# A change to a kernel

A Trainium2 kernel in Tile for eight cores. Each change is traced through the code before it is run; then its result is given, and at the end why.

## The inputs

From the reference program:

~~~python
kernel_name = 'mk_seq_postln_d2_jaxref_r4_4921a9'
~~~

The reference program's inputs, by name, type and shape, before any split over the cores:

~~~text
L0_attn_x: bfloat16 [8, 512, 256]
L0_attn_conv_w: bfloat16 [3, 256, 4]
L0_attn_conv_b: bfloat16 [3, 256]
L0_attn_wr_w: bfloat16 [3, 256, 256]
L0_attn_wr_b: bfloat16 [3, 256]
L0_attn_wi_w: bfloat16 [3, 256, 256]
L0_attn_wi_b: bfloat16 [3, 256]
L0_attn_log_a: bfloat16 [3, 256]
L0_attn_wo_w: bfloat16 [3, 256, 256]
L0_attn_norm_w: bfloat16 [3, 256]
L0_attn_norm_out_w: bfloat16 [256]
L0_ffn_Wg: bfloat16 [256, 8]
L0_ffn_W1: bfloat16 [8, 256, 512]
L0_ffn_W2: bfloat16 [8, 512, 256]
L1_attn_Wq: bfloat16 [256, 256]
L1_attn_Wk: bfloat16 [256, 256]
L1_attn_Wv: bfloat16 [256, 256]
L1_attn_rel_table: bfloat16 [511, 16]
L1_attn_gamma: bfloat16 [256]
L1_attn_beta: bfloat16 [256]
L1_ffn_router_w: bfloat16 [256, 16]
L1_ffn_router_b: bfloat16 [16]
L1_ffn_w1: bfloat16 [16, 256, 512]
L1_ffn_b1: bfloat16 [16, 512]
L1_ffn_w2: bfloat16 [16, 512, 256]
L1_ffn_b2: bfloat16 [16, 256]
~~~

## The kernel

This version passes the check below. Parts that the changes do not touch are left out, as marked.

~~~python
import math
from concourse import mybir
import concourse.bass as bass
AF = mybir.ActivationFunctionType
OP = mybir.AluOpType
AX = mybir.AxisListType
F32 = mybir.dt.float32
F32R = mybir.dt.float32r
BF16 = mybir.dt.bfloat16
RG = [list(range(8))]
LNEXP = "natural_log_exp_and_others"
TANH = "exp_and_others"
GELU = "gelu_and_others"
N_ITER = 10
CN = 256
def input_shard_spec():
    return {"L0_attn_x": (("core_a", "core_b", "hbm"), None, None)}
def kernel(tc, ins, outs):
    nc = tc.nc
    with nc.allow_low_precision(reason="bf16 data path with fp32 accumulation"):
        _kernel(nc, tc, ins, outs)
def _kernel(nc, tc, ins, outs):
    V, S, G, T = nc.vector, nc.scalar, nc.gpsimd, nc.tensor
    out = outs[0]
    cpool_cm = tc.sbuf_pool(name="const", bufs=1)
    cp = cpool_cm.__enter__()
# ... lines 27 to 32 left out
    ACT_, DVE_ = mybir.EngineType.Activation, mybir.EngineType.DVE
    order_cm = tc.manual_schedule(engines={ACT_, DVE_, mybir.EngineType.PE, mybir.EngineType.Pool})
    order_cm.__enter__()
    def bank(name, tag, bufs, shape=(128, 2, CN), dt=F32):
        return ps.tile(list(shape), dt, name=name, tag=tag, bufs=bufs)
    def setup_bank(name, shape, dt=F32):
        return ps.tile(list(shape), dt, name=name, tag="y", bufs=2)
    rows = lp.tile([128, 128], BF16, name="rows")
    V.memset(rows[:], 0.0)
    ident = cp.tile([128, 128], F32, name="ident")
    G.memset(ident[:], 0.0)
    G.affine_select(out=ident[:], in_=ident[:], compare_op=OP.not_equal, fill=1.0, base=0,
                    pattern=[[-1, 128]], channel_multiplier=1)
    identb = cp.tile([128, 128], BF16, name="identb")
    V.tensor_copy(identb[:], ident[:])
    identr = lp.tile([128, 128], F32R, name="identr")
    V.tensor_copy(identr[:], ident[:])
    xt_tok = lp.tile([128, 4, 256], BF16, name="xt_tok")
    nc.sync.dma_start(out=xt_tok[:], in_=ins["L0_attn_x"][0].rearrange("(t p) d -> p t d", p=128))
    cwr = lp.tile([6, 512], BF16, name="cwr")
    nc.sync.dma_start(out=cwr[:], in_=ins["L0_attn_conv_w"][:, :, :].flatten().rearrange("(r q) -> r q", q=512))
    voff = {}
    def load_rows(eng, n, r0, k):
        src = ins[n][:, :].flatten() if len(ins[n].shape) == 2 else ins[n][:]
        eng.dma_start(out=rows[r0:r0 + k, :], in_=src.rearrange("(r p) -> r p", p=128))
        voff[n] = r0
# ... lines 59 to 62 left out
    NR = 32
    wraw = {}
    def load_w(l, n):
        t = lp.tile([128, 2, 256], BF16, name=f"raw_{n}{l}")
        nc.sync.dma_start(out=t[:], in_=ins[f"L0_attn_{n}_w"][l].rearrange("(t p) i -> p t i", p=128))
        wraw[n, l] = t
# ... lines 69 to 76 left out
    wg = cp.tile([128, 2, 8], BF16, name="wg")
    nc.sync.dma_start(out=wg[:], in_=ins["L0_ffn_Wg"][:, :].rearrange("(t p) e -> p t e", p=128))
    w1a = wap.tile([128, 8, 2, 512], BF16, name="w1a")
    w2a = wap.tile([128, 8, 4, 256], BF16, name="w2a")
    wqkv = {}
    for n in ("q", "k", "v"):
        t = cp.tile([128, 2, 256], BF16, name=f"w{n}")
        nc.sync.dma_start(out=t[:], in_=ins[f"L1_attn_W{n}"][:, :].rearrange("(t p) i -> p t i", p=128))
        wqkv[n] = t
    rel = cp.tile([128, 4, 16], BF16, name="rel")
# ... lines 87 to 89 left out
    gb_row = cp.tile([1, 2, 256], BF16, name="gb_row")
    nc.sync.dma_start(out=gb_row[:, 0, :], in_=ins["L1_attn_gamma"][:].rearrange("(o d) -> o d", o=1))
    nc.sync.dma_start(out=gb_row[:, 1, :], in_=ins["L1_attn_beta"][:].rearrange("(o d) -> o d", o=1))
    rtw = cp.tile([128, 2, 16], BF16, name="rtw")
    nc.sync.dma_start(out=rtw[:], in_=ins["L1_ffn_router_w"][:, :].rearrange("(t p) e -> p t e", p=128))
    rtb = cp.tile([1, 16], BF16, name="rtb")
    nc.sync.dma_start(out=rtb[:], in_=ins["L1_ffn_router_b"][:].rearrange("(o d) -> o d", o=1))
    b1r = cp.tile([64, 128], BF16, name="b1r")
    nc.sync.dma_start(out=b1r[:], in_=ins["L1_ffn_b1"][:, :].flatten().rearrange("(r p) -> r p", p=128))
    b2r = cp.tile([128, 256], BF16, name="b2r")
# ... lines 100 to 105 left out
    cst = cp.tile([128, 8], F32, name="cst")
# ... lines 107 to 109 left out
    iot_i = lp.tile([128, 512], mybir.dt.int32, name="iot_i")
    G.iota(iot_i[:], pattern=[[1, 512]], base=1, channel_multiplier=0)
    iot = lp.tile([128, 512], F32, name="iot")
# ... lines 113 to 115 left out
    for l in range(3):
        st_["xs", l] = lp.tile([128, 2, 516], F32R, name=f"xs{l}")
        V.memset(st_["xs", l][:, :, 0:4].bitcast(F32), 0.0)
    xs = st_["xs", 0]
    L = lp.tile([128, 2, 513], F32, name="L")
    V.memset(L[:, :, 0:1], 0.0)
    xT = lp.tile([128, 2, 512], F32, name="xT")
# ... lines 123 to 125 left out
    cw = cp.tile([128, 4, 6], F32, name="cw")
    V.tensor_copy(cw[:], cwp[:, :, 0:6])
    diag = lp.tile([128, 24, 128], F32R, name="diag")
    def mk_diag(l, eng):
        for k in range(4):
            for d in range(2):
                eng.tensor_scalar(diag[:, (l * 4 + k) * 2 + d, :], ident[:], cw[:, k, l * 2 + d:l * 2 + d + 1], None, OP.mult)
# ... lines 133 to 140 left out
    def mk_wT(l, n, eng):
        t = lp.tile([128, 2, 256], F32R, name=f"T_{n}{l}")
        pt = setup_bank(f"wtp_{n}{l}", (128, 2, 256), BF16)
        for it in range(2):
            for ot in range(2):
                T.transpose(pt[:, it, ot * 128:(ot + 1) * 128], wraw[n, l][:, ot, it * 128:(it + 1) * 128], identb[:])
        if eng is S:
            S.copy(t[:], pt[:])
        else:
            V.tensor_copy(t[:], pt[:])
        wT[n, l] = t
    vp = setup_bank("vp", (128, 128), BF16)
    T.transpose(vp[:, :NR], rows[0:NR, :], identb[0:NR, 0:NR])
    vec = cp.tile([128, NR], F32, name="vec")
    V.tensor_copy(vec[:], vp[:, :NR])
    rowsr = lp.tile([128, 128], F32R, name="rowsr")
# ... lines 157 to 159 left out
    c4 = cp.tile([128, 6], F32, name="c4")
    c4b = cp.tile([128, 6], F32, name="c4b")
    c8 = cp.tile([128, 6], F32, name="c8")
    nc4 = cp.tile([128, 6], F32, name="nc4")
    rfl = cp.tile([128, 6], F32, name="rfl")
# ... lines 165 to 180 left out
    clampT = lp.tile([128, 6, 512], F32, name="clampT")
    def mk_clamp(i):
        G.tensor_scalar(clampT[:, i, :], iot[:], nc4[:, i:i + 1], -80.0, OP.mult, OP.add)
    ones_d = cp.tile([128, 128], F32R, name="ones_d")
    onesf = cp.tile([128, 128], F32, name="onesf")
    onesb = cp.tile([128, 128], BF16, name="onesb")
    w2n = lp.tile([128, 2, 128], F32R, name="w2n")
    eps_d = lp.tile([128, 128], F32R, name="eps_d")
    nwo = cp.tile([128, 2], F32, name="nwo")
# ... lines 190 to 192 left out
    def setup_rms():
        nw2 = cp.tile([128, 2], F32, name="nw2")
        G.tensor_tensor(nw2[:], vec[:, onw + 4:onw + 6], vec[:, onw + 4:onw + 6], OP.mult)
        G.tensor_tensor(nwo[:], vec[:, onw + 4:onw + 6], vec[:, ow:ow + 2], OP.mult)
        for d in range(2):
            G.tensor_scalar(w2n[:, d, :], onesf[:], nw2[:, d:d + 1], None, OP.mult)
        G.tensor_scalar(eps_d[:], onesf[:], 1e-6, None, OP.mult)
    def bias_mm(p, key, i):
        for d in range(2):
            T.matmul(p[:, d, :], lhsT=rowsr[:], rhs=identr[:, voff[key] + i + d:voff[key] + i + d + 1].to_broadcast([128, CN]),
                     start=(d == 0), stop=False, skip_group_check=True)
    def warm(src, n):
        for _ in range(n):
            T.matmul(st_["junk"][:, 1, :], lhsT=ones_d[:], rhs=src.bitcast(F32R), start=True, stop=True, skip_group_check=True)
    def conv_bias(l, c):
        xc = bank(f"xc{l}{c}", "xc", 2)
        bias_mm(xc, "L0_attn_conv_b", l * 2)
        st_["xc", l, c] = xc
    def conv(l, c, ds=(0, 1)):
        xc, xs = st_["xc", l, c], st_["xs", l]
        for d in ds:
            for k in range(4):
                T.matmul(xc[:, d, :], lhsT=diag[:, (l * 4 + k) * 2 + d, :], rhs=xs[:, d, 1 + k + c * CN:1 + k + c * CN + CN],
                         start=False, stop=(k == 3), skip_group_check=True)
    def evac(l, c, eng):
        xcr = lp.tile([128, 2, CN], F32R, name=f"xcr{l}{c}", tag="xcr", bufs=2)
        if eng is S:
            S.copy(xcr[:], st_["xc", l, c][:])
        else:
            V.tensor_copy(xcr[:], st_["xc", l, c][:])
        st_["xcr", l, c] = xcr
    def gate_bias(l, c, n):
        p = bank(f"{n}{l}{c}", "g", 3)
        bias_mm(p, "L0_attn_" + n + "_b", l * 2)
        st_["p" + n, l, c] = p
    def gate_mm(l, c, n):
        xcr, p = st_["xcr", l, c], st_["p" + n, l, c]
        for m in range(2):
            for k in range(2):
                T.matmul(p[:, m, :], lhsT=wT[n, l][:, k, m * 128:(m + 1) * 128], rhs=xcr[:, k, :], start=False, stop=(k == 1),
                         skip_group_check=True)
    def gate_act(l, c, n):
        r = lp.tile([128, 2, CN], F32, name=f"s{n}{l}{c}", tag="s" + n, bufs=2)
        S.activation(r[:], st_["p" + n, l, c][:], AF.Tanh, scale=0.5)
        st_[n, l, c] = r
    def log_scan(l, c, n=0):
        u = lp.tile([128, 2, CN], F32, name=f"u{l}{c}", tag="u", bufs=2)
# ... lines 240 to 247 left out
        df = lp.tile([128, 2, CN], F32, name=f"df{l}{c}", tag="df", bufs=2)
# ... lines 249 to 251 left out
    def decay2(l, c):
        a2 = lp.tile([128, 2, CN], F32, name=f"a2{l}{c}", tag="a2", bufs=2)
        for d in range(2):
            ci = l * 2 + d
            S.activation(a2[:, d, :], st_["u", l, c][:, d, :], AF.Exp, scale=2.0, bias=c8[:, ci:ci + 1])
        st_["a2", l, c] = a2
    def clip(l, c):
        a2 = st_["a2", l, c]
        V.tensor_scalar(a2[:], a2[:], 1.0, -1e-6, OP.subtract, OP.min)
    def gated(l, c):
        V.scalar_tensor_tensor(st_["wi", l, c][:], st_["wi", l, c][:], 1.0, st_["xc", l, c][:], OP.add, OP.mult)
    def root(l, c):
        a2 = st_["a2", l, c]
        S.activation(a2[:], a2[:], AF.Ln, scale=-1.0)
        S.activation(a2[:], a2[:], AF.Exp, scale=0.5, bias=c_lnh)
    def decay1(l, c):
        df = st_["df", l, c]
        for d in range(2):
            ci = l * 2 + d
            S.activation(df[:, d, :], df[:, d, :], AF.Exp, bias=c4[:, ci:ci + 1])
    def product(l, c):
        gi = st_["wi", l, c]
        V.tensor_tensor(gi[:], gi[:], st_["a2", l, c][:], OP.mult)
    def scan(l, c):
        if c == 0:
            st_["h", l] = lp.tile([128, 2, 512], F32R, name=f"h{l}", tag="h", bufs=1)
        h = st_["h", l]
        o0 = c * CN
        for d in range(2):
            init = 0.0 if c == 0 else h[:, d, o0 - 1:o0].bitcast(F32)
            V.tensor_tensor_scan(h[:, d, o0:o0 + CN], st_["df", l, c][:, d, :], st_["wi", l, c][:, d, :], init, OP.mult, OP.add)
    def out_proj(l, c):
        h = st_["h", l]
        o0 = c * CN
        y = bank(f"y{l}{c}", "y", 2)
        for m in range(2):
            for k in range(2):
                T.matmul(y[:, m, :], lhsT=wT["wo", l][:, k, m * 128:(m + 1) * 128], rhs=h[:, k, o0:o0 + CN], start=(k == 0), stop=(k == 1))
        st_["y", l, c] = y
    def rms(l, c):
        y = st_["y", l, c]
        sq = lp.tile([128, 2, CN], F32R, name=f"sq{l}{c}", tag="sq", bufs=2)
# ... lines 294 to 303 left out
        r = lp.tile([128, CN], F32, name=f"rstd{l}{c}", tag="rstd", bufs=2)
# ... lines 305 to 307 left out
    def normed(l, c):
        for d in range(2):
            V.scalar_tensor_tensor(st_["xs", l + 1][:, d, 4 + c * CN:4 + (c + 1) * CN], st_["y", l, c][:, d, :],
                                   vec[:, onw + l * 2 + d:onw + l * 2 + d + 1], st_["r", l, c][:], OP.mult, OP.mult)
    def consts_a():
        pass
    def consts_b():
        mod_i = lp.tile([128, 128], mybir.dt.int32, name="mod_i")
        G.iota(mod_i[:], pattern=[[1, 128]], base=128, channel_multiplier=-1)
        V.tensor_single_scalar(mod_i[:], mod_i[:], 7, op=OP.bitwise_and)
        same = cp.tile([128, 128], BF16, name="same")
        samef = lp.tile([128, 128], F32, name="samef")
        V.tensor_copy(samef[:], mod_i[:])
        V.tensor_single_scalar(same[:], samef[:], 0.0, op=OP.is_equal)
        jrow = cp.tile([128, N_ITER + 1, 3], F32, name="jrow")
# ... lines 323 to 327 left out
    mk_clamp(0)
# ... lines 329 to 343 left out
    for l in range(3):
# ... lines 345 to 382 left out
        if l == 0:
            for i in range(2, 6):
                mk_clamp(i)
            setup_rms()
        elif l == 1:
            for d in range(2):
                G.tensor_copy(xT[:, d, :], st_["xs", 0][:, d, 4:516].bitcast(F32))
        if l < 2:
# ... lines 391 to 393 left out
            conv(l + 1, 0)
            S.preload_act_table_set(TANH)
            if l == 0:
                consts_b()
# ... lines 398 to 406 left out
    x1 = lp.tile([128, 2, 512], F32, name="x1")
    x1b = cp.tile([128, 2, 512], BF16, name="x1b")
    def perm_out(ap, c):
        v_ = ap.rearrange("p d (qb qa) -> p d qa qb", qb=16)[:, :, c * 16:(c + 1) * 16, ::-1]
        return v_
    def perm_in(ap):
        return ap.rearrange("p d (qa qb) -> p d qa qb", qb=16)
    vv, mms, vrs = [], [], []
    for c in range(2):
        y, r = st_["y", 2, c], st_["r", 2, c]
        v = lp.tile([128, 2, CN], F32, name=f"v1{c}", tag="swr", bufs=2)
        vsq = lp.tile([128, 2, CN], F32R, name=f"v1sq{c}", tag="sq", bufs=2)
# ... lines 419 to 431 left out
    for c in range(2):
        v, mm = vv[c], mms[c]
        var = lp.tile([128, CN], F32, name=f"var1{c}", tag="var", bufs=2)
# ... lines 435 to 445 left out
    x1l = cp.tile([128, 2, 512], BF16, name="x1l")
# ... lines 447 to 451 left out
    order_cm = tc.manual_schedule(engines={ACT_, mybir.EngineType.PE})
# ... lines 453 to 457 left out
    w1b = wp.tile([128, 16, 2, 512], BF16, name="w1b")
    w2b = wp.tile([128, 16, 4, 256], BF16, name="w2b")
    m0_cm = tc.sbuf_pool(name="m0", bufs=1)
    mp = m0_cm.__enter__()
    p0_cm = tc.psum_pool(name="ps1", bufs=1, reuse_waits="tile")
    p0 = p0_cm.__enter__()
    def small(name, shape, dt=F32):
        return p0.tile(list(shape), dt, name=name, tag="s", bufs=2)
    def big(name, shape):
        return p0.tile(list(shape), F32, name=name, tag="b", bufs=3)
    Y = mp.tile([128, 8, 4, 256], BF16, name="Y")
    hms = {}
    def ffn1(e):
        hm = mp.tile([128, 4, 512], BF16, name=f"hm{e}", tag="hm", bufs=3)
        for f2 in range(2):
            p = big(f"h{e}{f2}", (128, 2, 512))
            for f in range(2):
                for k in range(2):
                    T.matmul(p[:, f, :], lhsT=w1a[:, e, k, (f2 * 2 + f) * 128:(f2 * 2 + f + 1) * 128], rhs=x1b[:, k, :],
                             start=(k == 0), stop=(k == 1))
                    yield
            S.activation(hm[:, f2 * 2:f2 * 2 + 2, :], p[:], AF.Gelu)
        hms[e] = hm
    def ffn2(e):
        p = big(f"y{e}", (128, 4, 256))
        for t in range(4):
            for f in range(4):
                T.matmul(p[:, t, :], lhsT=hms[e][:, f, t * 128:(t + 1) * 128], rhs=w2a[:, e, f, :], start=(f == 0), stop=(f == 3))
                if f % 2:
                    yield
        S.copy(Y[:, e], p[:])
    def ffn_all():
        for e in range(8):
            yield from ffn1(e)
            if e > 0:
                yield from ffn2(e - 1)
    ffn_it = ffn_all()
    def pump(n):
        for _ in range(n):
            if next(ffn_it, 0) == 0:
                return
    lg = small("lg", (128, 4, 8))
    def logits(xx, first):
        for k in range(2):
            for t in range(4):
                T.matmul(lg[:, t, :], lhsT=xx[:, k, t * 128:(t + 1) * 128], rhs=wg[:, k, :], start=(first and k == 0 and t == 0),
                         stop=(not first and k == 1), skip_group_check=True)
    logits(x1b, True)
    pump(3)
    logits(x1l, False)
    sm = mp.tile([128, 4, 4], F32, name="sm")
    pr = mp.tile([128, 4, 8], F32, name="pr")
    pw = mp.tile([128, 4, 8], F32, name="pw")
    qrt = mp.tile([128, 4], F32, name="qrt")
    G.memset(qrt[:], -0.25)
    V.tensor_reduce(sm[:, 0, :], lg[:], axis=AX.X, op=OP.max)
    V.tensor_tensor(pw[:], lg[:], sm[:, 0, :].unsqueeze(2).to_broadcast([128, 4, 8]), OP.subtract)
    S.activation(pr[:], pw[:], AF.Exp)
    S.activation(pw[:], pw[:], AF.Exp, scale=0.25)
    S.preload_act_table_set(GELU)
    V.tensor_reduce(sm[:, 1, :], pr[:], axis=AX.X, op=OP.add)
    G.tensor_tensor(sm[:, 3, :], sm[:, 1, :], qrt[:], OP.pow)
    V.reciprocal(sm[:, 2, :], sm[:, 1, :])
    V.tensor_tensor(pr[:], pr[:], sm[:, 2, :].unsqueeze(2).to_broadcast([128, 4, 8]), OP.mult)
    V.tensor_tensor(pw[:], pw[:], sm[:, 3, :].unsqueeze(2).to_broadcast([128, 4, 8]), OP.mult)
    allp = mp.tile([128, 8, 32], F32, name="allp")
# ... lines 524 to 530 left out
    b1 = cp.tile([128, 64], F32, name="b1")
# ... lines 532 to 534 left out
    gbt = cp.tile([128, 2, 256], F32, name="gbt")
    V.tensor_copy(gbt[:], gbp[:].rearrange("p (t d) -> p t d", t=2))
    wpad = {}
    for n in ("q", "k"):
        t = cp.tile([128, 2, 16, 32], BF16, name=f"wpad{n}")
# ... lines 540 to 542 left out
    relr = mp.tile([128, 4, 16], BF16, name="relr")
# ... lines 544 to 547 left out
    vext = mp.tile([16, 1056], BF16, name="vext")
# ... lines 549 to 551 left out
    vscr = nc.dram_tensor("vscr", [16, 1056], BF16)
    nc.gpsimd.dma_start(out=vscr[:, :], in_=vext[:])
    wb = cp.tile([128, 4, 992], BF16, name="wb")
    for kt in range(4):
        nc.gpsimd.dma_start(out=wb[:, kt, :], in_=bass.AP(vscr, 4 * kt * 1056 + 31, [[1056, 4], [-1, 32], [1, 992]]))
    kones = cp.tile([128, 1], F32, name="kones")
# ... lines 558 to 560 left out
    blk = cp.tile([128, 4, 16], BF16, name="blk")
# ... lines 562 to 564 left out
    sel = cp.tile([128, 3, 128], BF16, name="sel")
    G.tensor_copy(sel[:], identb[:, 0:3].unsqueeze(2).to_broadcast([128, 3, 128]))
    pump(4)
    same, jrow = st_["sc"]
    pT = mp.tile([128, 256], F32, name="pT")
# ... lines 570 to 578 left out
    lo = mp.tile([128, 1], F32, name="lo")
    V.memset(lo[:], 0.0)
    thr = mp.tile([128, 3], F32, name="thr")
    V.tensor_copy(thr[:], jrow[:, 0, :])
    base = mp.tile([128, 3], F32, name="base")
    V.tensor_copy(base[:], jrow[:, 1, :])
    junk = mp.tile([128, 256], BF16, name="junk")
    junk3 = mp.tile([128, 3], F32, name="junk3")
    cnt = mp.tile([128, 3], BF16, name="cnt")
    nn = mp.tile([128, 1], F32, name="nn")
# ... lines 589 to 601 left out
    thb = mp.tile([128, 128], F32, name="thb")
# ... lines 603 to 606 left out
    gt = mp.tile([128, 4, 8], F32, name="gt")
    pm = mp.tile([128, 4, 8], F32, name="pm")
# ... lines 609 to 612 left out
    V.tensor_tensor(gt[:], pr[:], sm[:, 0, :].unsqueeze(2).to_broadcast([128, 4, 8]), OP.mult)
    V.tensor_tensor(pm[:], pm[:], gt[:], OP.add)
    V.tensor_reduce(sm[:, 1, :], pm[:], axis=AX.X, op=OP.max)
    V.tensor_tensor(gt[:], pm[:], sm[:, 1, :].unsqueeze(2).to_broadcast([128, 4, 8]), OP.is_ge)
    gtb = mp.tile([128, 4, 8], F32, name="gtb")
    V.tensor_tensor(gtb[:], gt[:], pm[:], OP.mult)
    x2t = cp.tile([128, 4, 256], BF16, name="x2t")
    x2 = cp.tile([128, 2, 512], BF16, name="x2")
    dg = mp.tile([128, 4, 7, 128], BF16, name="dg")
    v2 = mp.tile([128, 4, 256], F32, name="v2")
    st = mp.tile([128, 4, 6], F32, name="st0")
    mv = mp.tile([128, 4, 2], F32, name="mv0")
    rs = mp.tile([128, 4, 1], F32, name="rs0")
    mhalf = cp.tile([128, 2], F32, name="mhalf")
    G.memset(mhalf[:], -0.5)
    pump(1000)
    acc = big("acc", (128, 4, 256))
    for t in range(4):
        for d in range(2):
            T.matmul(acc[:, t, d * 128:(d + 1) * 128], lhsT=x1b[:, d, t * 128:(t + 1) * 128], rhs=identb[:],
                     start=(t % 2 == 0 and d == 0), stop=False, skip_group_check=True)
    for e in range(7):
        for t in range(4):
            if e < 5:
                V.tensor_scalar(dg[:, t, e, :], identb[:], gtb[:, t, e:e + 1], None, OP.mult)
            else:
                S.activation(dg[:, t, e, :], identb[:], AF.Copy, scale=gtb[:, t, e:e + 1])
    for e in range(7):
        for t in range(4):
            T.matmul(acc[:, t, :], lhsT=dg[:, t, e, :], rhs=Y[:, e, t, :], start=False, stop=(e == 6), skip_group_check=True)
    y7 = [p0.tile([128, 256], F32, name=f"y7{t}", tag=("s", "b", "b", "s")[t], bufs=(2, 3, 3, 2)[t]) for t in range(4)]
    for t in range(4):
        for f in range(4):
            T.matmul(y7[t][:], lhsT=hms[7][:, f, t * 128:(t + 1) * 128], rhs=w2a[:, 7, f, :], start=(f == 0), stop=(f == 3))
    for t in range(4):
        S.copy(v2[:, t, :], acc[:, t, :])
    S.preload_act_table_set(LNEXP)
    def ln2(t):
        V.scalar_tensor_tensor(v2[:, t, :], y7[t][:], gtb[:, t, 7:8], v2[:, t, :], OP.mult, OP.add)
        V.bn_stats(st[:, t, :], v2[:, t, :])
        V.bn_aggr(mv[:, t, :], st[:, t, :])
        G.tensor_scalar(rs[:, t, :], mv[:, t, 1:2], 1e-5, None, OP.add)
        G.tensor_tensor(rs[:, t, :], rs[:, t, :], mhalf[:, 0:1], OP.pow)
    def tr2(t):
        V.tensor_scalar(x2t[:, t, :], v2[:, t, :], mv[:, t, 0:1], rs[:, t, 0:1], OP.subtract, OP.mult)
        p = p0.tile([128, 256], BF16, name=f"x2p{t}", tag="b", bufs=3)
        for d in range(2):
            T.transpose(p[:, d * 128:(d + 1) * 128], x2t[:, t, d * 128:(d + 1) * 128], identb[:])
        S.copy(x2[:, :, t * 128:(t + 1) * 128], p[:].rearrange("p (d q) -> p d q", d=2))
    def warm2(n):
        for _ in range(n):
            T.matmul(wj[:], lhsT=onesb[:], rhs=x1b[:, 0, 0:256], start=True, stop=True)
    wj = small("wj", (128, 256))
    for t in range(4):
        ln2(t)
    warm2(20)
    for t in range(4):
        tr2(t)
        warm2((3, 3, 3, 5)[t])
    p0_cm.__exit__(None, None, None)
    m0_cm.__exit__(None, None, None)
    wa_cm.__exit__(None, None, None)
    at_cm = tc.sbuf_pool(name="at", bufs=1)
    ap = at_cm.__enter__()
    p1_cm = tc.psum_pool(name="ps2", bufs=1, reuse_waits="tile")
    p1 = p1_cm.__enter__()
    def one(name, shape, dt=F32):
        return cur["pool"].tile(list(shape), dt, name=name, tag="o", bufs=2)
    def two(name, shape=(128, 4, 256)):
        return cur["pool"].tile(list(shape), F32, name=name, tag="st", bufs=cur["nst"])
    cur = {"pool": p1, "nst": 3}
    Q = [ap.tile([128, 512], BF16, name=f"Q{g}") for g in range(4)]
    K = [ap.tile([128, 512], BF16, name=f"K{g}") for g in range(4)]
    Vt = ap.tile([128, 4, 16, 17], BF16, name="Vt")
    G.memset(Vt[:, :, :, 16:17], 1.0)
    P = {}
    sq = [ap.tile([128, 512], BF16, name=f"sqk{i}") for i in range(8)]
    def qk_mm(p, n, g):
        for k in range(2):
            T.matmul(p, lhsT=wpad[n][:, k, g * 4:(g + 1) * 4, :].rearrange("p h c -> p (h c)"), rhs=x2[:, k, :],
                     start=(k == 0), stop=(k == 1))
    def qk(g):
        if g < 3:
            p = two(f"qk{g}", (128, 2, 512))
            pq, pk = p[:, 0, :], p[:, 1, :]
        else:
            pq, pk = one(f"q{g}", (128, 512))[:], one(f"k{g}", (128, 512))[:]
        qk_mm(pq, "q", g)
        qk_mm(pk, "k", g)
        V.tensor_scalar(K[g][:], pk, kones[:, 0:1], None, OP.add)
        if g < 2:
            S.copy(Q[g][:], pq)
        else:
            V.tensor_copy(Q[g][:], pq)
    def sqs(g):
        for i, n in enumerate((Q[g], K[g])):
            (G if i == 1 and g < 3 else V).tensor_tensor(sq[g * 2 + i][:], n[:], n[:], OP.mult)
    def new_P(h, g):
        P[h, g] = ap.tile([128, 4, 4, 256], BF16, name=f"P{h}{g}", tag="P", bufs=4)
    def scores(h, g, i):
        jp, kp = i % 2, i // 2
        p = two(f"st{h}{g}{i}")
        for kk in range(2):
            for jj in range(2):
                j, k = jp * 2 + jj, kp * 2 + kk
                T.matmul(p[:, jj * 2 + kk, :], lhsT=K[g][j * 32:j * 32 + 17, k * 128:(k + 1) * 128],
                         rhs=Q[g][j * 32:j * 32 + 17, h * 256:(h + 1) * 256], start=True, stop=True, tile_position=(j * 32, 0))
        S.activation(P[h, g][:, jp * 2:jp * 2 + 2, kp * 2:kp * 2 + 2, :], p[:].rearrange("p (j k) q -> p j k q", j=2), AF.Exp, scale=1.0 / 16)
    oo = [ap.tile([128, 2, 256], F32, name=f"oo{h}") for h in range(2)]
    ob = [ap.tile([128, 2, 256], BF16, name=f"ob{h}") for h in range(2)]
    opp = {}
    def pv(h, g, j, t):
        if (h, g) not in opp:
            opp[h, g] = one(f"op{h}{g}", (128, 2, 4, 17))
        op = opp[h, g]
        for k in range(4):
            T.matmul(op[:, t, j, :], lhsT=P[h, g][:, j, k, t * 128:(t + 1) * 128], rhs=Vt[:, k, g * 4 + j, :],
                     start=(k == 0), stop=(k == 3))
        if (j, t) == (3, 1):
            rc = ap.tile([128, 2, 4], F32, name=f"rc{h}{g}", tag="rc", bufs=2)
            V.reciprocal(rc[:], op[:, :, :, 16])
            ov = oo[h][:, :, g * 64:(g + 1) * 64]
            V.tensor_tensor(ov.rearrange("p t (j c) -> p t j c", c=16), op[:, :, :, 0:16],
                            rc[:].unsqueeze(3).to_broadcast([128, 2, 4, 16]), OP.mult)
            V.tensor_tensor(ov, ov, ob[h][:, :, g * 64:(g + 1) * 64], OP.add)
    def bias_part(h, p, ss):
        pf = p[:].rearrange("p t h c -> p (t h) c")
        for s_ in ss:
            c0 = 32 * (8 * h + s_)
            if s_ < 4:
                o_, r_ = pf[:, s_, :], lambda k: Vt[:, k, s_, 0:16]
            elif s_ < 16:
                o_, r_ = pf[:, s_:s_ + 13:12, :], lambda k: Vt[:, k, s_ - 4:s_ + 1:4, 0:16][:, ::-1, :]
            else:
                o_, r_ = pf[:, s_ + 12, :], lambda k: Vt[:, k, s_ - 4, 0:16]
            for k in range(4):
                T.matmul(o_, lhsT=wb[:, k, c0:c0 + 128], rhs=r_(k), start=(k == 0), stop=(k == 3))
    def vproj(t):
        p = one(f"vp{t}", (128, 256))
        for k in range(2):
            T.matmul(p[:], lhsT=x2[:, k, t * 128:(t + 1) * 128], rhs=wqkv["v"][:, k, :], start=(k == 0), stop=(k == 1))
        V.tensor_copy(Vt[:, t, :, 0:16], p[:].rearrange("p (h c) -> p h c", c=16))
    def bias_out(h):
        V.tensor_copy(ob[h][:], bp[h][:].rearrange("p t h c -> p t (h c)"))
    for g in range(3):
        new_P(0, g)
# ... lines 759 to 761 left out
    scores(0, 0, 1)
# ... lines 763 to 777 left out
    def norms(g):
        for i in range(2):
            T.matmul(nq[i][:], lhsT=blk[:, g, :], rhs=sq[g * 2 + i][:], start=(g == 0), stop=(g == 3))
# ... lines 781 to 786 left out
    nm = ap.tile([16, 4], F32, name="nm")
# ... lines 788 to 790 left out
    nmb = ap.tile([16, 1], BF16, name="nmb")
    V.tensor_single_scalar(nmb[:], nm[:, 2:3], 3600.0 * 256.0, op=OP.is_le)
    scores(0, 2, 2)
    scores(0, 2, 3)
    bp = {0: one("bp0", (128, 2, 16, 16))}
    bias_part(0, bp[0], range(20))
    fp = one("fp", (1, 1))
    T.matmul(fp[:], lhsT=nmb[:], rhs=onesb[0:16, 0:1], start=True, stop=True)
    flag = ap.tile([1, 1], mybir.dt.int32, name="flag")
    V.tensor_copy(flag[:], fp[:])
    bias_out(0)
    xb = ap.tile([128, 4, 256], F32, name="xb")
    for t in range(4):
        G.tensor_tensor(xb[:, t, :], x2t[:, t, :], gbt[:, 1, :], OP.add)
    safe = nc.values_load(flag[0:1, 0:1], min_val=0, max_val=16)
    with tc.If(safe < 16, preferred_fallthrough_block=False):
        mpad = ap.tile([128, 4, 128], BF16, name="mpad")
        mx = ap.tile([128, 4, 4], F32, name="mx")
        for g in range(4):
            V.memset(mpad[:], 0.0)
            for t in range(4):
                for j in range(4):
                    p = two(f"s{g}{t}{j}", (128, 512))
                    T.matmul(p[:], lhsT=Q[g][j * 32:j * 32 + 16, t * 128:(t + 1) * 128], rhs=K[g][j * 32:j * 32 + 16, :],
                             start=True, stop=True, tile_position=(j * 32, 0))
                    V.tensor_reduce(mx[:, t, j:j + 1], p[:], axis=AX.X, op=OP.max)
                V.tensor_single_scalar(mpad[:, t, 16:128:32], mx[:, t, :], -1.0, op=OP.mult)
            p = one(f"mt{g}", (128, 512), BF16)
            for t in range(4):
                T.transpose(p[:, t * 128:(t + 1) * 128], mpad[:, t, :], identb[:])
            V.tensor_tensor(Q[g][:], Q[g][:], p[:], OP.add)
        for g in range(3):
            for k in range(4):
                scores(0, g, k)
    x3 = [ap.tile([128, 2, 256], BF16, name=f"x3{h}") for h in range(2)]
    x3T = [cp.tile([128, 2, 256], BF16, name=f"x3T{h}") for h in range(2)]
    st = [ap.tile([128, 2, 6], F32, name=f"st{h}") for h in range(2)]
    mv = [ap.tile([128, 2, 2], F32, name=f"mv{h}") for h in range(2)]
    rs = [ap.tile([128, 2], F32, name=f"rs{h}") for h in range(2)]
    def stats(src, h, eps):
        for t in range(2):
            V.bn_stats(st[h][:, t, :], src[:, t, :])
            V.bn_aggr(mv[h][:, t, :], st[h][:, t, :])
        G.tensor_scalar(rs[h][:], mv[h][:, :, 1], eps, None, OP.add)
        G.tensor_tensor(rs[h][:], rs[h][:], mhalf[:], OP.pow)
    def ln_a(h):
        stats(oo[h], h, 1e-3)
    def ln_b(h):
        o_ = oo[h]
        for t in range(2):
            V.scalar_tensor_tensor(o_[:, t, :], o_[:, t, :], mv[h][:, t, 0:1], gbt[:, 0, :], OP.subtract, OP.mult)
            V.scalar_tensor_tensor(o_[:, t, :], o_[:, t, :], rs[h][:, t:t + 1], xb[:, h * 2 + t, :], OP.mult, OP.add)
        stats(o_, h, 1e-5)
    def ln_c(h):
        o_ = oo[h]
        for t in range(2):
            V.tensor_scalar(x3[h][:, t, :], o_[:, t, :], mv[h][:, t, 0:1], rs[h][:, t:t + 1], OP.subtract, OP.mult)
    def tr3(h):
        for t in range(2):
            p = one(f"x3t{h}{t}", (128, 256), BF16)
            for d in range(2):
                T.transpose(p[:, d * 128:(d + 1) * 128], x3[h][:, t, d * 128:(d + 1) * 128], identb[:])
            V.tensor_copy(x3T[h][:, :, t * 128:(t + 1) * 128], p[:].rearrange("p (d q) -> p d q", d=2))
    e1_cm = tc.sbuf_pool(name="m1", bufs=1)
    ep = e1_cm.__enter__()
    cT = [ep.tile([128, 256], BF16, name=f"cT{h}") for h in range(2)]
    gb = {(h, e): ep.tile([128, 8, 256], BF16, name=f"gb{h}{e}") for h in range(2) for e in (0, 8)}
    for h in range(2):
        G.memset(cT[h][:], 0.0)
    m8 = [ep.tile([128, 2, 8], F32, name=f"m8{h}") for h in range(2)]
    ge = [ep.tile([128, 2, 16], F32, name=f"ge{h}") for h in range(2)]
    l1 = [ep.tile([128, 2, 16], F32, name=f"l1{h}") for h in range(2)]
    s4 = [ep.tile([128, 2, 2], F32, name=f"s4{h}") for h in range(2)]
    cmb = [ep.tile([128, 2, 16], BF16, name=f"cmb{h}") for h in range(2)]
    epow = ep.tile([128, 2, 16], F32, name="epow")
    G.memset(epow[:], math.e)
    def route(h):
        lg = one(f"lg1{h}", (128, 2, 16))
        for t in range(2):
            for k in range(2):
                T.matmul(lg[:, t, :], lhsT=x3T[h][:, k, t * 128:(t + 1) * 128], rhs=rtw[:, k, :], start=(k == 0), stop=False)
            T.matmul(lg[:, t, :], lhsT=onesb[0:1, :], rhs=rtb[:], start=False, stop=True)
        for t in range(2):
            V.max(m8[h][:, t, :], lg[:, t, :])
        V.tensor_tensor(l1[h][:], lg[:], m8[h][:, :, 0:1].to_broadcast([128, 2, 16]), OP.subtract)
        V.tensor_tensor(ge[h][:], lg[:], m8[h][:, :, 3:4].to_broadcast([128, 2, 16]), OP.is_ge)
        if h == 0:
            S.activation(l1[h][:], l1[h][:], AF.Exp)
        else:
            for t in range(2):
                G.tensor_tensor(l1[h][:, t, :], epow[:, t, :], l1[h][:, t, :], OP.pow)
    def weights(h):
        V.tensor_tensor(l1[h][:], l1[h][:], ge[h][:], OP.mult)
        V.tensor_reduce(s4[h][:, 0, :], l1[h][:], axis=AX.X, op=OP.add)
        V.reciprocal(s4[h][:, 1, :], s4[h][:, 0, :])
        V.tensor_tensor(cmb[h][:], l1[h][:], s4[h][:, 1, :].unsqueeze(2).to_broadcast([128, 2, 16]), OP.mult)
    def gates(h):
        p = one(f"cTp{h}", (16, 256), BF16)
        for t in range(2):
            T.transpose(p[:, t * 128:(t + 1) * 128], cmb[h][:, t, :], identb[:])
        V.tensor_copy(cT[h][0:16, :], p[:])
        cscr = nc.dram_tensor(f"cscr{h}", [16, 256], BF16)
        nc.sync.dma_start(out=cscr[:, :], in_=cT[h][0:16, :])
        for e0 in (0, 8):
            nc.sync.dma_start(out=gb[h, e0][:], in_=bass.AP(cscr, e0 * 256, [[0, 128], [256, 8], [1, 256]]))
    def bias_chunk(i):
        if i == 0:
            bp[1] = one("bp1", (128, 2, 16, 16))
        bias_part(1, bp[1], (i,))
        if i == 19:
            bias_out(1)
    def pv_chunks(h, g):
        return [lambda j=j, t=t: pv(h, g, j, t) for j in range(4) for t in range(2)]
    fill = []
    for g in range(4):
        fill += pv_chunks(0, g)
    fill += [lambda: ln_a(0), lambda: ln_b(0), lambda: ln_c(0)]
    fill += [lambda i=i: bias_chunk(i) for i in range(20)]
    for g in range(4):
        fill += pv_chunks(1, g)
    at = {26: lambda: tr3(0), 28: lambda: route(0), 30: lambda: weights(0)}
    for n in range(12, 32):
# ... lines 913 to 917 left out
        if n % 2:
            if n - 1 in at:
                at[n - 1]()
            for _ in range(10):
                if len(fill) > 8:
                    fill.pop(0)()
    gates(0)
    mine = ep.tile([128, 4, 256], BF16, name="mine")
    every = ep.tile([128, 4, 8, 256], BF16, name="every")
    st1 = ep.tile([128, 4, 6], F32, name="st1")
    mv1 = ep.tile([128, 4, 2], F32, name="mv1")
    rs1 = ep.tile([128, 4, 1], F32, name="rs1")
    S.preload_act_table_set(GELU)
    order_cm.__exit__(None, None, None)
    order_cm = tc.manual_schedule(engines={ACT_, DVE_, mybir.EngineType.PE})
    order_cm.__enter__()
    p1_cm.__exit__(None, None, None)
    p2_cm = tc.psum_pool(name="ps3", bufs=1, reuse_waits="tile")
    cur["pool"] = p2_cm.__enter__()
    cur["nst"] = 2
    ov = out[:, :, :].rearrange("r (qa qb) d -> qb qa r d", qb=16)
    oacc = {}
    def start_acc(c):
        oacc[c] = cur["pool"].tile([128, 2, 256], F32, name=f"oa{c}", tag="oa", bufs=2)
        for tt in range(2):
            for d in range(2):
                T.matmul(oacc[c][:, tt, d * 128:(d + 1) * 128], lhsT=x3T[c][:, d, tt * 128:(tt + 1) * 128], rhs=identb[:],
                         start=(tt == 0 and d == 0), stop=False, skip_group_check=True)
            T.matmul(oacc[c][:, tt, :], lhsT=cT[c][:, tt * 128:(tt + 1) * 128], rhs=b2r[:], start=False, stop=False, skip_group_check=True)
    def up(c, e):
        hm = ep.tile([128, 4, 256], BF16, name=f"hm{c}_{e}", tag="hm", bufs=4)
        p = two(f"hh{c}_{e}")
        for f in range(4):
            for k in range(2):
                T.matmul(p[:, f, :], lhsT=w1b[:, e, k, f * 128:(f + 1) * 128], rhs=x3T[c][:, k, :], start=(k == 0), stop=(k == 1))
        for f in range(4):
            S.activation(hm[:, f, :], p[:, f, :], AF.Gelu, bias=b1[:, e * 4 + f:e * 4 + f + 1])
        if c == 0 and e < 3:
            gp = one(f"gp{e}", (128, 256))
            T.matmul(gp[:], lhsT=sel[:, e, :], rhs=cT[0][:], start=True, stop=True)
            gt_ = ep.tile([128, 256], BF16, name=f"gt{e}", tag="gt", bufs=2)
            V.tensor_copy(gt_[:], gp[:])
            row = gt_[:]
        else:
            row = gb[c, e // 8 * 8][:, e % 8, :]
        V.tensor_tensor(hm[:], hm[:], row.unsqueeze(1).to_broadcast([128, 4, 256]), OP.mult)
        return hm
    def down(c, e, hm):
        for tt in range(2):
            for f in range(4):
                T.matmul(oacc[c][:, tt, :], lhsT=hm[:, f, tt * 128:(tt + 1) * 128], rhs=w2b[:, e, f, :],
                         start=False, stop=(e == 15 and f == 3), skip_group_check=True)
    extra = {
        0: lambda: [f() for f in fill],
        2: lambda: ln_a(1),
        4: lambda: ln_b(1),
        6: lambda: ln_c(1),
        7: lambda: tr3(1),
        8: lambda: route(1),
        12: lambda: weights(1),
        13: lambda: gates(1),
        16: lambda: start_acc(1),
    }
    with tc.collective(replica_groups=RG, shared_outs=[every[:]], sems=4) as cc:
        sems = cc.sems
        def finish(c):
            for tt in range(2):
                t = c * 2 + tt
                V.bn_stats(st1[:, t, :], oacc[c][:, tt, :])
                V.bn_aggr(mv1[:, t, :], st1[:, t, :])
                V.tensor_single_scalar(rs1[:, t, :], mv1[:, t, 1:2], 1e-5, op=OP.add)
                G.tensor_tensor(rs1[:, t, :], rs1[:, t, :], mhalf[:, 0:1], OP.pow)
                V.tensor_scalar(mine[:, t, :], oacc[c][:, tt, :], mv1[:, t, 0:1], rs1[:, t, 0:1], OP.subtract, OP.mult)
                inc = cc.remote_dma_broadcast_einops(every[:, t], mine[:, t, :], remote_sem=sems[t], repeat="R p f -> S p R f")
            for tt in range(2):
                t = c * 2 + tt
                cc.wait_inc(sems[t], inc, acquire=[every[:, t]])
                for j in range(4):
                    eng = nc.sync if (j % 2 == 0 or c == 0) else nc.scalar
                    eng.dma_start(out=ov[15 - (4 * t + j)], in_=every[j * 32:(j + 1) * 32, t])
        queue = []
        def drop():
            job = queue.pop(0)
            down(*job)
            if job[:2] == (0, 15):
                finish(0)
        for n in range(32):
            c, e = divmod(n, 16)
            hm = up(c, e)
            if n == 1:
                start_acc(0)
            if len(queue) == 2:
                drop()
            queue.append((c, e, hm))
            if n in extra:
                extra[n]()
# ... lines 1014 to 1023 left out
~~~

## The check

Each version is built for the chip and then run in the instruction-level simulator with its race detector on. The run must end, and the outputs must be finite and agree with the reference within bounds. A version can fail by a data race, a semaphore race, a deadlock, NaN or inf, wrong values, a read of memory that it has not written, or a refusal by the build. The simulator fills memory that was never written with NaN and refuses most reads of bytes that still belong to an earlier tile. Tile gives a tile its slot at its first write; tiles of one tag take their slots in the order in which the code first writes them, while other ready work may be reordered; a deadlock over slots is found when the kernel is built.

## Change 1, to the kernel above

~~~diff
--- before.py
+++ after.py
@@ -325,6 +325,10 @@
                 G.memset(jrow[:, it, j:j + 1], (j + 1) * 4.0 ** -(it + 1))
         st_["sc"] = (same, jrow)
     st_["junk"] = bank("junk", "ms", 1)
+    cT = [cp.tile([128, 256], BF16, name=f"cT{h}") for h in range(2)]
+    epow = cp.tile([128, 2, 16], F32, name="epow")
+    mhalf = cp.tile([128, 2], F32, name="mhalf")
+    qrt = cp.tile([128, 4], F32, name="qrt")
     mk_clamp(0)
     mk_clamp(1)
     conv_bias(0, 0)
@@ -387,6 +391,11 @@
         elif l == 1:
             for d in range(2):
                 G.tensor_copy(xT[:, d, :], st_["xs", 0][:, d, 4:516].bitcast(F32))
+            for h in range(2):
+                G.memset(cT[h][:], 0.0)
+            G.memset(epow[:], math.e)
+            G.memset(mhalf[:], -0.5)
+            G.memset(qrt[:], -0.25)
         if l < 2:
             normed(l, 0)
             warm(st_["h", l][:, 1, CN:2 * CN].bitcast(F32), 3)
@@ -508,8 +517,6 @@
     sm = mp.tile([128, 4, 4], F32, name="sm")
     pr = mp.tile([128, 4, 8], F32, name="pr")
     pw = mp.tile([128, 4, 8], F32, name="pw")
-    qrt = mp.tile([128, 4], F32, name="qrt")
-    G.memset(qrt[:], -0.25)
     V.tensor_reduce(sm[:, 0, :], lg[:], axis=AX.X, op=OP.max)
     V.tensor_tensor(pw[:], lg[:], sm[:, 0, :].unsqueeze(2).to_broadcast([128, 4, 8]), OP.subtract)
     S.activation(pr[:], pw[:], AF.Exp)
@@ -618,43 +625,54 @@
     V.tensor_tensor(gtb[:], gt[:], pm[:], OP.mult)
     x2t = cp.tile([128, 4, 256], BF16, name="x2t")
     x2 = cp.tile([128, 2, 512], BF16, name="x2")
-    dg = mp.tile([128, 4, 7, 128], BF16, name="dg")
-    v2 = mp.tile([128, 4, 256], F32, name="v2")
+    dg = mp.tile([128, 4, 5, 128], BF16, name="dg")
+    v2 = [mp.tile([128, 256], F32, name=f"v2{t}") for t in range(4)]
     st = mp.tile([128, 4, 6], F32, name="st0")
     mv = mp.tile([128, 4, 2], F32, name="mv0")
     rs = mp.tile([128, 4, 1], F32, name="rs0")
-    mhalf = cp.tile([128, 2], F32, name="mhalf")
-    G.memset(mhalf[:], -0.5)
     pump(1000)
     acc = big("acc", (128, 4, 256))
     for t in range(4):
         for d in range(2):
             T.matmul(acc[:, t, d * 128:(d + 1) * 128], lhsT=x1b[:, d, t * 128:(t + 1) * 128], rhs=identb[:],
                      start=(t % 2 == 0 and d == 0), stop=False, skip_group_check=True)
-    for e in range(7):
+    order_cm.__exit__(None, None, None)
+    order_cm = tc.manual_schedule(engines={ACT_, DVE_, mybir.EngineType.PE})
+    order_cm.__enter__()
+    for e in range(5):
         for t in range(4):
-            if e < 5:
-                V.tensor_scalar(dg[:, t, e, :], identb[:], gtb[:, t, e:e + 1], None, OP.mult)
-            else:
-                S.activation(dg[:, t, e, :], identb[:], AF.Copy, scale=gtb[:, t, e:e + 1])
-    for e in range(7):
+            V.tensor_scalar(dg[:, t, e, :], identb[:], gtb[:, t, e:e + 1], None, OP.mult)
+    def dg_act(t):
+        for e in (5, 6):
+            S.activation(dgs[t][:, e - 5, :], identb[:], AF.Copy, scale=gtb[:, t, e:e + 1])
+    def gate(t, e):
+        T.matmul(acc[:, t, :], lhsT=dg[:, t, e, :] if e < 5 else dgs[t][:, e - 5, :], rhs=Y[:, e, t, :], start=False, stop=(e == 6),
+                 skip_group_check=True)
+    for e in range(5):
         for t in range(4):
-            T.matmul(acc[:, t, :], lhsT=dg[:, t, e, :], rhs=Y[:, e, t, :], start=False, stop=(e == 6), skip_group_check=True)
+            gate(t, e)
     y7 = [p0.tile([128, 256], F32, name=f"y7{t}", tag=("s", "b", "b", "s")[t], bufs=(2, 3, 3, 2)[t]) for t in range(4)]
+    dgs = [mp.tile([128, 2, 128], BF16, name=f"dgs{t}") for t in range(4)]
+    dg_act(0)
+    dg_act(1)
     for t in range(4):
         for f in range(4):
             T.matmul(y7[t][:], lhsT=hms[7][:, f, t * 128:(t + 1) * 128], rhs=w2a[:, 7, f, :], start=(f == 0), stop=(f == 3))
-    for t in range(4):
-        S.copy(v2[:, t, :], acc[:, t, :])
+        gate(t, 5)
+        gate(t, 6)
+        S.copy(v2[t][:], acc[:, t, :])
+        if t < 2:
+            dg_act(t + 2)
     S.preload_act_table_set(LNEXP)
     def ln2(t):
-        V.scalar_tensor_tensor(v2[:, t, :], y7[t][:], gtb[:, t, 7:8], v2[:, t, :], OP.mult, OP.add)
-        V.bn_stats(st[:, t, :], v2[:, t, :])
+        V.scalar_tensor_tensor(v2[t][:], y7[t][:], gtb[:, t, 7:8], v2[t][:], OP.mult, OP.add)
+        V.bn_stats(st[:, t, :], v2[t][:])
         V.bn_aggr(mv[:, t, :], st[:, t, :])
         G.tensor_scalar(rs[:, t, :], mv[:, t, 1:2], 1e-5, None, OP.add)
         G.tensor_tensor(rs[:, t, :], rs[:, t, :], mhalf[:, 0:1], OP.pow)
+    def x2_tok(t):
+        V.tensor_scalar(x2t[:, t, :], v2[t][:], mv[:, t, 0:1], rs[:, t, 0:1], OP.subtract, OP.mult)
     def tr2(t):
-        V.tensor_scalar(x2t[:, t, :], v2[:, t, :], mv[:, t, 0:1], rs[:, t, 0:1], OP.subtract, OP.mult)
         p = p0.tile([128, 256], BF16, name=f"x2p{t}", tag="b", bufs=3)
         for d in range(2):
             T.transpose(p[:, d * 128:(d + 1) * 128], x2t[:, t, d * 128:(d + 1) * 128], identb[:])
@@ -665,21 +683,27 @@
     wj = small("wj", (128, 256))
     for t in range(4):
         ln2(t)
-    warm2(20)
+        if t > 0:
+            x2_tok(t - 1)
+    x2_tok(3)
+    warm2(8)
     for t in range(4):
         tr2(t)
         warm2((3, 3, 3, 5)[t])
     p0_cm.__exit__(None, None, None)
     m0_cm.__exit__(None, None, None)
     wa_cm.__exit__(None, None, None)
+    order_cm.__exit__(None, None, None)
+    order_cm = tc.manual_schedule(engines={ACT_, mybir.EngineType.PE})
+    order_cm.__enter__()
     at_cm = tc.sbuf_pool(name="at", bufs=1)
     ap = at_cm.__enter__()
     p1_cm = tc.psum_pool(name="ps2", bufs=1, reuse_waits="tile")
     p1 = p1_cm.__enter__()
     def one(name, shape, dt=F32):
         return cur["pool"].tile(list(shape), dt, name=name, tag="o", bufs=2)
-    def two(name, shape=(128, 4, 256)):
-        return cur["pool"].tile(list(shape), F32, name=name, tag="st", bufs=cur["nst"])
+    def two(name, shape=(128, 4, 256), dt=F32):
+        return cur["pool"].tile(list(shape), dt, name=name, tag="st", bufs=cur["nst"])
     cur = {"pool": p1, "nst": 3}
     Q = [ap.tile([128, 512], BF16, name=f"Q{g}") for g in range(4)]
     K = [ap.tile([128, 512], BF16, name=f"K{g}") for g in range(4)]
@@ -692,17 +716,18 @@
             T.matmul(p, lhsT=wpad[n][:, k, g * 4:(g + 1) * 4, :].rearrange("p h c -> p (h c)"), rhs=x2[:, k, :],
                      start=(k == 0), stop=(k == 1))
     def qk(g):
-        if g < 3:
+        if g in (1, 2):
             p = two(f"qk{g}", (128, 2, 512))
             pq, pk = p[:, 0, :], p[:, 1, :]
         else:
             pq, pk = one(f"q{g}", (128, 512))[:], one(f"k{g}", (128, 512))[:]
         qk_mm(pq, "q", g)
         qk_mm(pk, "k", g)
+        opp["q", g] = pq
         V.tensor_scalar(K[g][:], pk, kones[:, 0:1], None, OP.add)
-        if g < 2:
+        if g < 1:
             S.copy(Q[g][:], pq)
-        else:
+        elif g > 1:
             V.tensor_copy(Q[g][:], pq)
     def sqs(g):
         for i, n in enumerate((Q[g], K[g])):
@@ -759,6 +784,7 @@
     qk(0)
     qk(1)
     scores(0, 0, 0)
+    S.copy(Q[1][:], opp["q", 1])
     scores(0, 0, 1)
     qk(2)
     scores(0, 0, 2)
@@ -793,12 +819,11 @@
     scores(0, 2, 2)
     scores(0, 2, 3)
     bp = {0: one("bp0", (128, 2, 16, 16))}
-    bias_part(0, bp[0], range(20))
+    bias_part(0, bp[0], range(8))
     fp = one("fp", (1, 1))
     T.matmul(fp[:], lhsT=nmb[:], rhs=onesb[0:16, 0:1], start=True, stop=True)
     flag = ap.tile([1, 1], mybir.dt.int32, name="flag")
     V.tensor_copy(flag[:], fp[:])
-    bias_out(0)
     xb = ap.tile([128, 4, 256], F32, name="xb")
     for t in range(4):
         G.tensor_tensor(xb[:, t, :], x2t[:, t, :], gbt[:, 1, :], OP.add)
@@ -815,7 +840,7 @@
                              start=True, stop=True, tile_position=(j * 32, 0))
                     V.tensor_reduce(mx[:, t, j:j + 1], p[:], axis=AX.X, op=OP.max)
                 V.tensor_single_scalar(mpad[:, t, 16:128:32], mx[:, t, :], -1.0, op=OP.mult)
-            p = one(f"mt{g}", (128, 512), BF16)
+            p = two(f"mt{g}", (128, 512), BF16)
             for t in range(4):
                 T.transpose(p[:, t * 128:(t + 1) * 128], mpad[:, t, :], identb[:])
             V.tensor_tensor(Q[g][:], Q[g][:], p[:], OP.add)
@@ -853,17 +878,12 @@
             V.tensor_copy(x3T[h][:, :, t * 128:(t + 1) * 128], p[:].rearrange("p (d q) -> p d q", d=2))
     e1_cm = tc.sbuf_pool(name="m1", bufs=1)
     ep = e1_cm.__enter__()
-    cT = [ep.tile([128, 256], BF16, name=f"cT{h}") for h in range(2)]
     gb = {(h, e): ep.tile([128, 8, 256], BF16, name=f"gb{h}{e}") for h in range(2) for e in (0, 8)}
-    for h in range(2):
-        G.memset(cT[h][:], 0.0)
     m8 = [ep.tile([128, 2, 8], F32, name=f"m8{h}") for h in range(2)]
     ge = [ep.tile([128, 2, 16], F32, name=f"ge{h}") for h in range(2)]
     l1 = [ep.tile([128, 2, 16], F32, name=f"l1{h}") for h in range(2)]
     s4 = [ep.tile([128, 2, 2], F32, name=f"s4{h}") for h in range(2)]
     cmb = [ep.tile([128, 2, 16], BF16, name=f"cmb{h}") for h in range(2)]
-    epow = ep.tile([128, 2, 16], F32, name="epow")
-    G.memset(epow[:], math.e)
     def route(h):
         lg = one(f"lg1{h}", (128, 2, 16))
         for t in range(2):
@@ -901,41 +921,34 @@
             bias_out(1)
     def pv_chunks(h, g):
         return [lambda j=j, t=t: pv(h, g, j, t) for j in range(4) for t in range(2)]
-    fill = []
+    fill = [lambda i=i: bias_part(0, bp[0], range(i, i + 2)) for i in range(8, 20, 2)] + [lambda: bias_out(0)]
     for g in range(4):
         fill += pv_chunks(0, g)
-    fill += [lambda: ln_a(0), lambda: ln_b(0), lambda: ln_c(0)]
-    fill += [lambda i=i: bias_chunk(i) for i in range(20)]
+    fill += [lambda: ln_a(0)]
+    tail = [lambda i=i: bias_chunk(i) for i in range(20)]
     for g in range(4):
-        fill += pv_chunks(1, g)
-    at = {26: lambda: tr3(0), 28: lambda: route(0), 30: lambda: weights(0)}
+        tail += pv_chunks(1, g)
+    tail.insert(24, lambda: ln_c(0))
+    tail.insert(12, lambda: ln_b(0))
+    fill += tail
+    at = {28: lambda: tr3(0)}
     for n in range(12, 32):
         h, r = divmod(n, 16)
         g, i = divmod(r, 4)
         if i == 0:
             new_P(h, g)
         scores(h, g, i)
-        if n % 2:
-            if n - 1 in at:
-                at[n - 1]()
-            for _ in range(10):
-                if len(fill) > 8:
-                    fill.pop(0)()
-    gates(0)
+        if n - 1 in at:
+            at[n - 1]()
+        for _ in range({12: 0, 13: 0, 14: 0, 15: 20}.get(n, 10 * (n % 2))):
+            if len(fill) > 8:
+                fill.pop(0)()
+    route(0)
     mine = ep.tile([128, 4, 256], BF16, name="mine")
     every = ep.tile([128, 4, 8, 256], BF16, name="every")
     st1 = ep.tile([128, 4, 6], F32, name="st1")
     mv1 = ep.tile([128, 4, 2], F32, name="mv1")
     rs1 = ep.tile([128, 4, 1], F32, name="rs1")
-    S.preload_act_table_set(GELU)
-    order_cm.__exit__(None, None, None)
-    order_cm = tc.manual_schedule(engines={ACT_, DVE_, mybir.EngineType.PE})
-    order_cm.__enter__()
-    p1_cm.__exit__(None, None, None)
-    p2_cm = tc.psum_pool(name="ps3", bufs=1, reuse_waits="tile")
-    cur["pool"] = p2_cm.__enter__()
-    cur["nst"] = 2
-    ov = out[:, :, :].rearrange("r (qa qb) d -> qb qa r d", qb=16)
     oacc = {}
     def start_acc(c):
         oacc[c] = cur["pool"].tile([128, 2, 256], F32, name=f"oa{c}", tag="oa", bufs=2)
@@ -952,6 +965,8 @@
                 T.matmul(p[:, f, :], lhsT=w1b[:, e, k, f * 128:(f + 1) * 128], rhs=x3T[c][:, k, :], start=(k == 0), stop=(k == 1))
         for f in range(4):
             S.activation(hm[:, f, :], p[:, f, :], AF.Gelu, bias=b1[:, e * 4 + f:e * 4 + f + 1])
+        return hm
+    def scale(c, e, hm):
         if c == 0 and e < 3:
             gp = one(f"gp{e}", (128, 256))
             T.matmul(gp[:], lhsT=sel[:, e, :], rhs=cT[0][:], start=True, stop=True)
@@ -961,12 +976,24 @@
         else:
             row = gb[c, e // 8 * 8][:, e % 8, :]
         V.tensor_tensor(hm[:], hm[:], row.unsqueeze(1).to_broadcast([128, 4, 256]), OP.mult)
-        return hm
     def down(c, e, hm):
         for tt in range(2):
             for f in range(4):
                 T.matmul(oacc[c][:, tt, :], lhsT=hm[:, f, tt * 128:(tt + 1) * 128], rhs=w2b[:, e, f, :],
                          start=False, stop=(e == 15 and f == 3), skip_group_check=True)
+    S.preload_act_table_set(GELU)
+    early = [up(0, 0)]
+    weights(0)
+    gates(0)
+    early.append(up(0, 1))
+    order_cm.__exit__(None, None, None)
+    order_cm = tc.manual_schedule(engines={ACT_, DVE_, mybir.EngineType.PE})
+    order_cm.__enter__()
+    p1_cm.__exit__(None, None, None)
+    p2_cm = tc.psum_pool(name="ps3", bufs=1, reuse_waits="tile")
+    cur["pool"] = p2_cm.__enter__()
+    cur["nst"] = 2
+    ov = out[:, :, :].rearrange("r (qa qb) d -> qb qa r d", qb=16)
     extra = {
         0: lambda: [f() for f in fill],
         2: lambda: ln_a(1),
@@ -1003,7 +1030,8 @@
                 finish(0)
         for n in range(32):
             c, e = divmod(n, 16)
-            hm = up(c, e)
+            hm = early.pop(0) if early else up(c, e)
+            scale(c, e, hm)
             if n == 1:
                 start_acc(0)
             if len(queue) == 2:
~~~

### Trace

1. The diff, in order.
   - `cT`, `epow`, `mhalf`, `qrt` become `cp` tiles allocated before `mk_clamp(0)`.
   - Their memsets go on Pool at `l == 1`; the old ones are removed.
   - `dg` shrinks to 5 experts, `v2` becomes four tiles, and `dgs[t]` holds experts 5 and 6.
   - DVE joins the manual order from the dg stage until `wa_cm` exits.
   - y7, gates 5 and 6, and the `acc` copies are interleaved per t. `x2_tok` is split from `tr2`. `warm2(20)` becomes 8.
   - `two` gets a dtype; `mt{g}` moves from tag "o" to "st".
   - `qk(0)` moves to two "o" tiles. The Q[1] copy is delayed through `opp["q", 1]`.
   - `bias_part(0)` is split at 8; the rest and `bias_out(0)` join `fill`. `ln_b`, `ln_c` go into `tail`; pop counts change.
   - `up` loses its gating to `scale`. Two `up` calls run in `ps2` before `ps3` opens.

2. New names and first writers. At `l == 1`, `G.memset(cT[h][:], 0.0)` and its three companions write all of each tile. The first readers come later: `qrt` in the softmax power, `mhalf` in `ln2`, `epow` in `route(1)`, `cT` in `gates`/`start_acc`. The memsets wait on nothing, so Pool's fixed order gains no new dependency. Growth in `cp` is 1024 + 128 + 16 bytes while `lp` lives (`mhalf` was already there); later `ep` shrinks by the same. The whole total cannot be formed from the printed lines.

3. Sizes in `mp`: old `dg` is 4·7·128·2 = 7168 bytes; new is 5120 + 4·512 = 7168. `v2` stays 4096. Nothing grows.

4. Can ACT and PE lock each other in the gate stage? ACT order: `dg_act(0)`, `dg_act(1)`, copy v2[0], `dg_act(2)`, copy v2[1], `dg_act(3)`, copies 2 and 3. PE order: y7[0], gate(0,5), gate(0,6), y7[1], gate(1,5), and so on. gate(2,5) needs `dg_act(2)`, which follows the copy of `acc[:, 0]`, which needs gate(0,6), earlier on PE. gate(3,5) needs `dg_act(3)`, behind copy 1, behind gate(1,6). Every edge points backward, so there is no cycle.

5. Does ACT collide with PE in a bank? `acc` is 4 KiB: t=0,1 in bank 0, t=2,3 in bank 1. Copy of t=0 reads bank 0 and gate(1,5) writes bank 0. The Trainium skill's PSUM page calls such an overlap a `PSUM_COLLISION`. Tile's bank-level tracking orders same-bank accesses of two engines within one tensor, and the copy is traced before gate(1,5), so PE waits for it. Gate(1,5) is not needed by that copy. Ordered, not racing.

6. Accumulation bits in `acc`: `start=(t % 2 == 0 and d == 0)` clears each bank once. t=0,d=0 clears bank 0; t=2,d=0 clears bank 1. No later `start` touches these banks; y7 starts hit other slots. Reading t=0 between other matmuls changes no bits. The sum for each t still has identity plus experts 0 to 6, then y7 with expert 7.

7. Slots in `ps1`: "b" has 3 slots (acc, y71, y72), "s" has 2 (y70, y73). `wj` needs y70 or y73 released; `ln2(0)` reads y70 and waits only on y7[0], v2[0] and `gtb`. `x2p0` needs acc, y71 or y72 freed: the copies and `ln2` do that. DVE order is dg, ln2(0), ln2(1), x2_tok(0), ln2(2), x2_tok(1), ln2(3), x2_tok(2), x2_tok(3). `x2_tok(t)` waits on Pool's `rs[:, t]`, which waits on `bn_aggr`, earlier on DVE. `tr2` reads `x2t` afterwards. `ln2` has one PSUM tensor input, which is legal.

8. `qk`: is `opp` bound at the first call? `opp = {}` stands before `def pv`, while `qk(0)` is called at old line 759, after it. Keys ("q", g) cannot equal integer pairs (h, g). The hunk shows old 759 to 764 as qk(0), qk(1), scores(0,0,0), scores(0,0,1), qk(2), scores(0,0,2), so no reader of Q[1] precedes the moved copy.

9. "st" slots there, 3 in number: qk1, st000, st001, then qk2. With st000's exp done its slot is free; qk1 frees after the V copy of K1 and ACT's Q[1] copy. ACT's sequence is Q0, exp 000, Q1, exp 001, all fed by earlier PE work. "o" holds q0 and k0, freed by ACT's first copy and an unordered DVE add. Lines 765 to 777 are left out; later "o" tiles need those two releases. Bank sum in `ps2`: 2 + 3·2 = 8.

10. `bp0` now lives across the If. "o" order: bp0, fp, then op00 in `fill`. fp frees at the flag copy. The If would otherwise ask "o" for `mt{g}`; it now takes "st", where 1 KiB of BF16 fits a 4 KiB slot and transposes keep the input dtype. Each bias group in bp0 runs k=0..3 complete before the next, so a later `start` clears only finished groups' bits. `range(8)` plus (8,9) to (18,19) covers 20.

11. `fill`: 6 + 1 + 32 + 1 = 40; `tail`: 20 + 32 + 2 = 54; total 94. Pops: n=15 takes 20, then 10 at each odd n, stopping at 8 left. Indexes: bias_out 6, pv(0,g) 7–38, ln_a 39, chunks 40–51, ln_b 52, chunks 53–60, pv(1,0) 61–64 and 66–69, ln_c 65, pv(1,1) 70–77, pv(1,2) 78–85, pv(1,3) 86–93.
   - n=15 pops 0–19: pv(0,0) ends at 14, freeing P[0,0] before P[1,0] is first written at n=16.
   - n=19 reaches 39: pv(0,3) is done, its scores came at n=12–15.
   - n=25 pops 60–69: ln_c runs; `ob[1]` is written at 60 before pv(1,0) finishes.
   - n=27 pops 70–79: indexes 78 and 79 follow scores(1,2,3), issued at that n.
   - n=29 pops 80–85; 86–93 remain, exactly pv(1,3), whose "o" tile is then created in `ps3`.

12. `tr3(0)` runs at n=29, after ln_c at n=25, before pops 80–85. op12 is then open in one "o" slot. x3t00 takes the slot op11 left; x3t01 needs x3t00 released by its V copy. Slots come from a free pool, not strict rotation, so op12 need not be released first. DVE is unordered in this phase, so nothing blocks that copy. No cycle.

13. Early `up`: x3T[0] is written by tr3(0), `w1b` and `b1` earlier. ACT order: `route(0)` Exp, preload GELU, eight Gelu calls; no Exp follows, since `route(1)` uses Pool's power. `hh0_0`, `hh0_1` use `ps2` and are read only by those Gelu calls, before `ps3` tiles reuse the banks under Tile's waits.

14. Main loop: n=0 pops hm0_0, n=1 pops hm0_1, n=2 calls `up(0, 2)`. `scale` runs before `down` queues it; `hm` has 4 slots, with the queue at 2. gp0, op13, gp1 share two "o" slots, each freed by DVE work that precedes the next need. `ps3` banks: 2·2 + 2 + 2 = 8. `start_acc(0)` at n=1 precedes the first `drop` at n=2. Collective lines are unchanged.

15. Weighing: no fault was found. The riskiest access is `S.copy(v2[t][:], acc[:, t, :])` beside PE's gates in one bank; it is ordered by trace order and the bank tracking. Residual doubt is the SBUF growth of about 1.2 KiB in `cp` and the partly omitted "o" sequence. The forecast is that the version will pass.

Verdict before the run: it passes the check (chance of passing: 82 in 100).

### Result

The version passed the check.

## Why change 1 passed

A near version deadlocked:

~~~text
concourse.bass_interp.DeadlockException: Deadlock detected!
Tile mt0_1942 (needed by I-1886, BassTileConditionalBlock from kernel.py::814) is waiting for a slot of tag 'o' of pool 'ps2' (bufs=2); only 1 of that tag's slots is held (by bp0_1830), but this control-flow block can't start until as many are free as its body uses.
If the tiles on a line above must be live at the same time, raise bufs= for their tag or give some of them another tag.
Core 0, ins I-2232, InstMatmult from kernel.py::727 deadlocked waiting for instruction I-2124, InstTensorTensor from kernel.py::829 to complete in instruction I-2232
[cut]
~~~

From that version to this one (the hunks that bear on the fault; 19 others are left out):

~~~diff
--- before.py
+++ after.py
@@ -688,6 +703,6 @@
     def one(name, shape, dt=F32):
         return cur["pool"].tile(list(shape), dt, name=name, tag="o", bufs=2)
-    def two(name, shape=(128, 4, 256)):
-        return cur["pool"].tile(list(shape), F32, name=name, tag="st", bufs=cur["nst"])
+    def two(name, shape=(128, 4, 256), dt=F32):
+        return cur["pool"].tile(list(shape), dt, name=name, tag="st", bufs=cur["nst"])
     cur = {"pool": p1, "nst": 3}
     Q = [ap.tile([128, 512], BF16, name=f"Q{g}") for g in range(4)]
@@ -824,5 +841,5 @@
                     V.tensor_reduce(mx[:, t, j:j + 1], p[:], axis=AX.X, op=OP.max)
                 V.tensor_single_scalar(mpad[:, t, 16:128:32], mx[:, t, :], -1.0, op=OP.mult)
-            p = one(f"mt{g}", (128, 512), BF16)
+            p = two(f"mt{g}", (128, 512), BF16)
             for t in range(4):
                 T.transpose(p[:, t * 128:(t + 1) * 128], mpad[:, t, :], identb[:])
~~~

The change could most easily have broken at the slots of tag "o" around `with tc.If(safe < 16, ...)`. `bp[0]` now stays open across the block, because the rest of `bias_part(0, ...)` and `bias_out(0)` moved into `fill`, after it.

By its message, the near version also held `bp0` at the block, but it kept `p = one(f"mt{g}", (128, 512), BF16)` in the body. Its message gives the deciding rule: the block "can't start until as many are free as its body uses". Tag "o" has bufs=2 and `bp0_1830` held one, so the body must have asked for two.

The cycle likely closes through PE's fixed order. I-2232, likely a score matmul, waits for I-2124, the body's update of `Q[g]` (line 829 by the hunk's numbering). The remaining `bias_part` matmuls, which must finish before `bp0` can be released, likely stand later on PE.

This version has `p = two(f"mt{g}", (128, 512), BF16)`, so the body asks "o" for nothing. Its "st" tiles need slots whose earlier holders, in the printed lines, are released by Exps, copies and adds that do not depend on the body. In the kernel before the change, `bias_out(0)` stood before the If, so `bp0` could be released first. The near version was refused while building, so it was never run in the simulator.

On a chip. No chip run of this version is shown, and a pass in the simulator leaves that open.

The trace in hindsight. Step 10 decided it: "bp0 now lives across the If", and `mt{g}` "now takes "st"". It missed that the whole block waits until the "st" slots its body uses are free, so it never checked that the "st" slots free up before the If. Step 15 named the `acc` copy as the riskiest access; the near version broke at the slots of `mt{g}` instead.

Step 2 is false in "later `ep` shrinks by the same": `ep` loses 1024 + 128 = 1152 bytes, while the 16 bytes of `qrt` leave `mp`.

Step 13's "`w1b` and `b1` earlier" rests partly on left-out loads, and step 9's later "o" tiles on left-out lines. The pass settles the space doubt and the "o" sequence of step 15.

To carry over. When a PSUM tile's last read is moved past a Tile If, count the slots of its tag that the body uses: by the message, the block starts only when that many are free, so a tile held across it can deadlock the build.
